# A change to a kernel

A Trainium2 kernel in raw Bass. Each change is traced through the code before it is run; then its result is given, and at the end why.

## The inputs

From the reference program:

~~~python
kernel_name = 'mk_flamingo_gated_d2_seqx_r2_d05e49'
~~~

The reference program's inputs, by name, type and shape:

~~~text
x: float32 [2, 2048, 512]
ctx_1024: float32 [2, 77, 512]
mask_BxS2_bf0: bool [2, 77]
g_xattn: float32 [2]
g_ffn: float32 [2]
L0_xattn_W: float32 [512, 512]
L0_xattn_b: float32 [512]
L0_ffn_w_up: float32 [2048, 512]
L0_ffn_w_down: float32 [512, 2048]
L1_xattn_Wq: float32 [512, 512]
L1_xattn_bq: float32 [512]
L1_xattn_Wkv: float32 [512, 1024]
L1_xattn_bkv: float32 [1024]
L1_xattn_Wout: float32 [512, 512]
L1_xattn_bout: float32 [512]
L1_ffn_gate_w: float32 [2048, 512]
L1_ffn_up_w: float32 [2048, 512]
L1_ffn_down_w: float32 [512, 2048]
L1_ffn_s_in: float32 [1]
L1_ffn_s_in_down: float32 [1]
~~~

## The kernel

This version passes the check below. Parts that the changes do not touch are left out, as marked.

~~~python
import numpy as np
import concourse.bass as bass
from concourse import mybir
from contextlib import ExitStack
F32, F16, BF16, F8 = mybir.dt.float32, mybir.dt.float16, mybir.dt.bfloat16, mybir.dt.float8e4
U8, U16, U32 = mybir.dt.uint8, mybir.dt.uint16, mybir.dt.uint32
ALU = mybir.AluOpType
ACT = mybir.ActivationFunctionType
AX = mybir.AxisListType
P = 128
B, S, D = 2, 2048, 512
M = 77
F = 2048
KD = D // P
KF = F // P
TILES = 4
T = TILES * P
GROUPS = B * S // T
HEADS, HD = 16, 32
HC = P // HD
NC = HEADS // HC
BLOCK = 16
PIECES = F * D // (P * F)
# ... lines 24 to 27 left out
FP4_PIECES = [(n, i) for n in range(3) for i in range(PIECES)]
QUANT_PARTS = 5
START1 = (0, 1, 6, 7)
STATS1_AT = {2: (2,), 3: (3,)}
# ... lines 32 to 37 stand in the diff
UP_AT = {T2_AT + 1 + i: i for i in range(UPS_A)}
VAR4_AT = TILES * NC + 1
# ... lines 40 to 65 left out
TAIL_PARTS = ((0, 1), (2,), (3,), (4,))
PREP_SLOTS = SLOT_STATS1
# ... lines 68 to 99 stand in the diff
            return sb(name, [P, n], F32)
        gate_in, tg = cols("gate_in", 4), cols("tg", 4)
# ... lines 102 to 108 left out
        x_sc, x_g, h_sc, h_g, half_cg, kap, kd, cg, kap_s, hs_sc, hs_g = (each[:, i:i + 1] for i in range(11))
        xin = sb("xin", [P, TILES, D], F32)
        xb = sb("xb", [P, TILES, D], F32)
        x3 = sb("x3", [P, TILES, D], F32)
        xt = [sb(f"xt{i}", [P, KD, T], F16) for i in range(2)]
        region = sb("region", [P, 2 * KF * T], F16)
# ... lines 115 to 121 left out
        def f32_at(at, n):
            return region[:, at:at + 2 * n].bitcast(F32)
# ... lines 124 to 134 stand in the diff
        assert at <= 2 * half - 2 * D
        g32 = sb("g32", [P, 2, T], F32)
        sq, acc = sb("sq", [P, T], F32), sb("acc", [P, T], F32)
        on3 = acc[:, :]
# ... lines 139 to 144 left out
        rn, nm1, rs1, rr1 = (cols(n, TILES) for n in ("rn", "nm1", "rs1", "rr1"))
        ms, rms, rr2 = (cols(n, TILES) for n in ("ms", "rms", "rr2"))
# ... lines 147 to 153 stand in the diff
        spare = pair[:, :, :].rearrange("p r f -> p (r f)").bitcast(F32)
        xqt = sb("xqt", [P, TILES, KD, P], BF16)
        hqt = sb("hqt", [P, KF, P], BF16)
        th = sb("th", [P, 2, D], F32)
        NB = F // BLOCK
        amax, sc, ex, sr = (cols(n, NB) for n in ("amax", "sc", "ex", "sr"))
# ... lines 160 to 192 stand in the diff
        sm = {n: ctx.enter_context(nc.semaphore("p_" + n)) for n in names}
        sg = {n: ctx.enter_context(nc.semaphore("g_" + n)) for n in per}
        def tile_at(n, lag):
            t, c = divmod(n - lag, NC)
            return t if c == NC - 1 and 0 <= t < TILES else None
# ... lines 198 to 210 stand in the diff
        @block.sync
# ... lines 212 to 219 stand in the diff
                name = f"loaded_piece{m % 2}"
                w = (gate_w, up_w, down_w)[n]
                if n < 2:
                    load(dst.rearrange("p (c d) -> p c d", c=TILES),
                         w.rearrange("(c p) d -> p c d", p=P)[:, TILES * i:TILES * (i + 1), :], name)
                else:
# ... lines 226 to 231 stand in the diff
                load(dst[:, :], src, "loaded_small")
            sp.sem_inc(sg["stored"], ahead["stored"])
            load(wkv_s, chunks(wkv, KD), "loaded_kv")
# ... lines 235 to 241 stand in the diff
                load(stage_dn[i].rearrange("p (k d) -> p k d", k=KF // 2),
# ... lines 243 to 250 stand in the diff
                    sp.wait_ge(sm["ctx_done"], 2)
                else:
                    sp.wait_ge(sm["wmax_part"], m - 1)
                load_piece(piece_in[m % 2], n, i, m)
# ... lines 255 to 267 stand in the diff
                    want(sp, made, g, CHUNKS * (t + 1))
                    if t >= 2 and i == 0:
                        want(sp, "dn", g, t - 1)
                    sp.dma_start_transpose(ht[i][:, t % 2], hn[i][:, t % 2]).then_inc(sg[done], 16)
            for m, (n, i) in enumerate(FP4_PIECES):
                if m < 2:
                    sp.wait_ge(sm["wmax_part"], len(FP4_PIECES) - 1 + m)
                else:
                    sp.wait_ge(sm["piece_read"], m - 1)
# ... lines 277 to 279 left out
                if m in HT_AFTER:
                    turn_ht(0, HT_AFTER[m])
# ... lines 282 to 289 stand in the diff
                    want(sp, "xqt", g, 16)
                sp.dma_start_transpose(xqt[:, 2 * h:2 * h + 2].rearrange("p t k c -> p (t k) c"),
                                       hq[:, 2 * h * D:2 * (h + 1) * D]).then_inc(sg["xqt"], 16)
            def turn_h(g, t):
# ... lines 294 to 296 left out
                sp.dma_start_transpose(hqt[:, :, :], hq[:, :]).then_inc(sg["hqt"], 16)
            def turn_last(g, a):
                want(sp, "hq", g, TILES + a)
                want(sp, "gu", g)
                sp.dma_start_transpose(last_t[:, a * KF // 2:(a + 1) * KF // 2, :],
                                       hq[:, 2 * a * D:2 * (a + 1) * D]).then_inc(sm[f"last_turn{a}"], 16)
            def store(g, b):
                want(sp, "out4", g, 2 * b + 2)
                sp.dma_start(out_g_ap[g, b], x3[:, 2 * b:2 * b + 2, :]).then_inc(sg["stored"], 16)
            def turns(g, g1, g2):
# ... lines 307 to 312 left out
                if g1 is not None:
# ... lines 314 to 327 stand in the diff
                    for a in range(2):
# ... lines 329 to 334 left out
        def _(pool):
            eng = nc.gpsimd
            eng.memset(ident[:, :], 0.0).then_inc(sm["pool_step"], 1)
            eng.memset(powers[:, 0, :], -0.5).then_inc(sm["pool_step"], 1)
            eng.memset(powers[:, 1, :], 0.5).then_inc(sm["pool_step"], 1)
            pool.wait_ge(sm["pool_step"], 3)
# ... lines 341 to 343 left out
            eng.tensor_tensor(w_o[1][:, :, :], spare_w, w_o[0][:, :, :], ALU.subtract).then_inc(sm["wout_lo"], 1)
            pool.wait_ge(sm["tern_part"], 2)
            eng.tensor_tensor(wsum[:, 1:2], wsum[:, 1:2], wsum[:, 2:3], ALU.add).then_inc(sm["pool_step"], 1)
            pool.wait_ge(sm["pool_step"], 4)
# ... lines 348 to 351 left out
            def root(stage, g):
                want(pool, f"var{stage}", g)
                eng.tensor_tensor(rstd[:, 0, :], ve[:, 0, :], powers[:, 0, :], ALU.pow).then_inc(sg[f"rstd{stage}"], 1)
            def root1(g, a):
# ... lines 356 to 370 stand in the diff
                for s in range(UP_SLOTS):
                    t, n = divmod(s, CHUNKS)
                    ns = slice(n * D, (n + 1) * D)
# ... lines 374 to 376 left out
                    eng.tensor_tensor(hn[1][:, t % 2, ns], g32[:, s % 2, :], hn[0][:, t % 2, ns],
                                      ALU.subtract).then_inc(sg["hl"], 1)
# ... lines 379 to 400 left out
        def _(act):
# ... lines 402 to 432 left out
            def up(g, s):
# ... lines 434 to 440 left out
                eng.activation(hn[0][:, t % 2, n * D:(n + 1) * D], bank[s % 2][:, :], ACT.Gelu).then_inc(sg["hh"], 1)
                want(act, "g32", g, s + 1)
                eng.activation(sq[:, :], g32[:, s % 2, :], ACT.Square,
                               accum_out=ssq[:, t, n:n + 1]).then_inc(sg["sq"], 1)
            def tanh4(g, u):
# ... lines 446 to 457 stand in the diff
                    want(act, "ql", g, c - 1)
                eng.activation(q32[:, c % 2, :], bank[2 + c % 2][:, :], ACT.Identity,
                               bias=bq[:, c:c + 1]).then_inc(sg["q32"], 1)
                eng.activation(qt[0][:, c, :], bank[2 + c % 2][:, :], ACT.Identity,
                               bias=bq[:, c:c + 1]).then_inc(sg["qh"], 1)
# ... lines 463 to 474 stand in the diff
                    m = n - 2
# ... lines 476 to 483 stand in the diff
                if t is not None:
                    want(act, "ott", g, t + 1)
                    if t:
                        want(act, "out3", g, t)
                    eng.activation(ot[0], bank[3][:, :].rearrange("p (k t) -> p k t", k=KD),
                                   ACT.Copy).then_inc(sg["oth"], 1)
# ... lines 490 to 519 left out
        def _(dve):
            eng = nc.vector
            steps = [0]
            def done(ins):
                steps[0] += 1
                ins.then_inc(sm["dve_step"], 1)
            def settle():
                dve.wait_ge(sm["dve_step"], steps[0])
            def split(hi, lo, src):
# ... lines 529 to 543 stand in the diff
                                       b0[:, c:c + 1], None, ALU.add))
            settle()
            eng.memset(th[0:1, 0, 0:1], 0.0).then_inc(sm["ctx_done"], 1)
# ... lines 547 to 554 left out
            done(eng.tensor_copy(crow[0:1], hi2[0:1]))
            dve.wait_ge(sm["loaded_q"], 16)
# ... lines 557 to 563 stand in the diff
                settle()
                split(vals0[0][:, b, :], vals0[1][:, b, :], sq[0:M, :])
                settle()
# ... lines 567 to 575 stand in the diff
            for c in range(NC):
                done(eng.tensor_scalar(kt, bank[c // 2][:, 256 * (c % 2):256 * (c % 2) + B * M], bk[:, c:c + 1], HD ** -0.5,
                                       ALU.add, ALU.mult))
                settle()
                for i in range(2):
                    for j in range(HC):
                        rows = slice(HD * j, HD * (j + 1))
# ... lines 583 to 585 left out
                        else:
                            done(eng.tensor_tensor(keys1[1][rows, :, c, j, :], src, keys1[0][rows, :, c, j, :], ALU.subtract))
                    settle()
# ... lines 589 to 595 stand in the diff
                dve.wait_ge(sm[name], 16 * len(stages))
# ... lines 597 to 623 left out
            def norm(stage, g, src, tiles=range(TILES)):
                want(dve, f"rstd{stage}", g, 1 + tiles[0] // 2 if stage == 1 else None)
                scale = rstd[:, 0, :]
                if stage == 2:
# ... lines 628 to 636 left out
                    scale = rn[:, :]
                for t in tiles:
                    eng.tensor_scalar(xn[:, t, :], src[:, t, :], mv[:, 0, t, 0:1], scale[:, t:t + 1],
                                      ALU.subtract, ALU.mult).then_inc(sg[f"xn{stage}"], 1)
            def x_lo(stage, g, t):
                want(dve, f"xh{stage}", g, t + 1)
                sl = slice(t * P, (t + 1) * P)
# ... lines 644 to 656 stand in the diff
                        norm_stats(1, g, (2, 3))
# ... lines 658 to 665 left out
                if (u := tile1_at(n, 4)) is not None:
                    want(dve, "p1h", g, u + 1)
                    eng.tensor_tensor(pt1[1][:, u % 2, :], bank[u % 2][0:M, P:2 * P], pt1[0][:, u % 2, :],
                                      ALU.subtract).then_inc(sg["p1l"], 1)
# ... lines 670 to 728 left out
            def quantise(src, scale, gain, parts, last, piece=None, tiles=range(TILES)):
                nt = len(tiles)
                bs, fs = (slice(tiles[0] * n, (tiles[0] + nt) * n) for n in (NB // 4, D))
                peaks, sc_, ex_, sr_ = (a[:, bs] for a in (amax, sc, ex, sr))
# ... lines 733 to 739 stand in the diff
                if 0 in parts:
                    done(eng.tensor_reduce(peaks, blocks, AX.X, ALU.max, apply_absolute_value=True))
# ... lines 742 to 759 left out
                if 4 in parts:
# ... lines 761 to 763 left out
                    eng.tensor_tensor(hq_pairs, pairs, wide, ALU.mult).then_inc(last, 1)
# ... lines 765 to 772 left out
                quantise(src, x_sc[:, :], x_g[:, :], parts, sg["xq"], tiles=(2 * a, 2 * a + 1))
# ... lines 774 to 789 stand in the diff
                    if t:
                        want(dve, "hqt", g, 16 * t)
# ... lines 792 to 794 left out
            def out4(g, t, b=7):
                want(dve, "dn4", g, t + 1)
                eng.scalar_tensor_tensor(x3[:, t, :], bank[b][:, :], kd[:, :], x3[:, t, :], ALU.mult,
                                         ALU.add).then_inc(sg["out4"], 1)
            def prepare(m, q):
                n, i = FP4_PIECES[m]
                if q == PREPS[0][1]:
                    if i == 0:
                        block_scales(kept_w[n], th[:, 0, :], th[:, 1, :], kept_w[n], scale_w[n],
# ... lines 804 to 811 stand in the diff
                eng.tensor_reduce(nm3[:, n % 2, :], bank[4 + n % 2][:, 0:HC * M].rearrange("p (h m) -> p h m", h=HC),
                                  AX.X, ALU.max, negate=True).then_inc(sg["nm3"], 1)
            def attend(g, n):
                t = tile_at(n, 5)
                if t is not None:
# ... lines 817 to 838 stand in the diff
                    eng.tensor_tensor(ot[1], bank[3][:, :].rearrange("p (k t) -> p k t", k=KD), ot[0],
                                      ALU.subtract).then_inc(sg["otl"], 1)
                t = tile_at(n, 9)
                if t is not None:
# ... lines 843 to 845 left out
                    eng.scalar_tensor_tensor(x3[:, t, :], bank[3][:, :], tg[:, 1:2], xb[:, t, :],
                                             ALU.mult, ALU.add).then_inc(sg["x3"], 1)
# ... lines 848 to 935 left out
                eng.tensor_reduce(wmax[:, n:n + 1], kept_w[n], AX.X, ALU.max).then_inc(sm["wmax_all"], 1)
# ... lines 937 to 959 left out
            scalar(h_g[:, :], kap[:, :], SHRINK, ALU.mult)
# ... lines 961 to 968 stand in the diff
            g = GROUPS - 1
# ... lines 970 to 1002 left out
        def _(pe):
            mm, tr = nc.tensor.matmul, nc.tensor.transpose
            def product(out, pairs):
                for n, (lhs, rhs) in enumerate(pairs):
                    last = mm(out, lhs, rhs, start=(n == 0), stop=(n == len(pairs) - 1))
                return last
            pe.wait_ge(sm["loaded_w0t"], 2 * 16)
            for c in range(KD):
                cs = slice(c * P, (c + 1) * P)
                last = product(bank[6 + c // 2][:, 256 * (c % 2):256 * (c % 2) + B * M],
                               [(w0t_s[:, k, cs], ct[:, k, :]) for k in range(KD)])
            last.then_inc(sm["ctx_psum"], 1)
            pe.wait_ge(sm["loaded_w0"], 16)
            pe.wait_ge(sm["ctx_done"], 1)
            for c in range(KD):
                product(bank[2 + c // 2][:, 256 * (c % 2):256 * (c % 2) + B * M],
# ... lines 1019 to 1028 stand in the diff
            last.then_inc(sm["ctx_psum"], 1)
            pe.wait_ge(sm["tern_done"], 3)
# ... lines 1031 to 1038 stand in the diff
                    want(pe, "x1", g, t + 3)
                elif stage == 3:
                    want(pe, "hh", g)
                for k in range(KD):
                    last = tr(state_bank(stage, t)[:, k * P:(k + 1) * P], xn[:, t, k * P:(k + 1) * P], ident[:, :])
                last.then_inc(sg[f"tr{stage}"], 1)
            def stage1(g, n):
                if (u := tile1_at(n, 2)) is not None:
                    b = u // 2
                    want(pe, "xl1", g, u + 1)
                    sl = slice(u * P, (u + 1) * P)
# ... lines 1050 to 1088 left out
            def down(g, t, q, first, halves=(0, 1)):
# ... lines 1090 to 1095 left out
                for f in [4 * q + 2 * h + j for h in halves for j in range(2)]:
                    for i in range(2):
                        last = mm(bank[2 + t % 2][:, :], ht[i][:, t % 2, f, :], w_dn[:, f, :],
                                  start=(f == 0 and i == 0), stop=(f == KF - 1 and i == 1))
                if q == 3 and 1 in halves:
# ... lines 1101 to 1124 stand in the diff
                if q == 0:
                    want(pe, "qh", g + 1)
                    want(pe, "hqt", g)
                for k in range(4 * q, 4 * q + 4):
                    last = mm(bank[3][:, :], hqt[:, k, :], w_down[:, k, :], start=(k == 0), stop=(k == KF - 1))
                if q == 3:
                    last.then_inc(sg["dn4"], 1)
# ... lines 1132 to 1141 left out
            def scores(g, n):
# ... lines 1143 to 1148 left out
                if n >= 2:
                    want(pe, "p3", g, n - 1)
# ... lines 1151 to 1158 stand in the diff
                if 4 <= n <= TILES * NC + 3:
# ... lines 1160 to 1184 stand in the diff
                    want(pe, "on3", g, t + 1)
# ... lines 1186 to 1189 left out
                    for k in range(KD):
                        last = tr(bank[3][:, k * P:(k + 1) * P], on3[:, k * P:(k + 1) * P], ident[:, :])
                    last.then_inc(sg["ott"], 1)
# ... lines 1193 to 1228 left out
                    if s4 is not None and s in DOWN4_LAST:
                        down4(s4, DOWN4_LAST[s])
# ... lines 1231 to 1238 stand in the diff
            g = GROUPS - 1
            phase_a(g, None)
# ... lines 1241 to 1246 left out
            for k in range(KF):
                if k % (KF // 2) == 0:
                    pe.wait_ge(sm[f"last_turn{2 * k // KF}"], 16)
                last = mm(bank[7][:, :], last_t[:, k, :], w_down[:, k, :], start=(k == 0), stop=(k == KF - 1))
            last.then_inc(sg["dn4"], 1)
def kernel(x, ctx_1024, mask_BxS2_bf0, g_xattn, g_ffn, L0_xattn_W, L0_xattn_b, L0_ffn_w_up, L0_ffn_w_down,
# ... lines 1253 to 1256 left out
    def rows(a, n):
        return np.broadcast_to(a, (n,) + a.shape)
    def by_chunk(a):
        return a.reshape(KD, P).T
    ctx_1024 = np.asarray(ctx_1024)
# ... lines 1262 to 1268 stand in the diff
        w_up_t=np.asarray(L0_ffn_w_up).T, w_dn_t=np.asarray(L0_ffn_w_down).T,
        wq=L1_xattn_Wq, bq_c=by_chunk(np.asarray(L1_xattn_bq)),
        wkv=L1_xattn_Wkv, bk_c=by_chunk(bkv[:D]), bv_r=rows(bkv[D:], M),
# ... lines 1272 to 1282 left out
~~~

## The check

Each version is built for the chip and then run in the instruction-level simulator with its race detector on. The run must end, and the outputs must be finite and agree with the reference within bounds. A version can fail by a data race, a semaphore race, a deadlock, NaN or inf, wrong values, a read of memory that it has not written, or a refusal by the build. The simulator fills memory that was never written with NaN and refuses most reads of bytes that still belong to an earlier tile.

## Change 1, to the kernel above

~~~diff
--- before.py
+++ after.py
@@ -32,6 +32,7 @@
 NORM1_AT = 5
 LATE_QUANT, LATE_DOWN, LATE_OUT = 2, (4, 5, 6, 7), 8
 VAR2_AT = START1[-1] + 7
+STATS1_STEP = max(STATS1_AT)
 NORM2_AT = VAR2_AT + 2
 T2_AT = NORM2_AT + 1
 UPS_A = 8
@@ -68,32 +69,33 @@
 PREPS = [(m, q) for m in range(len(FP4_PIECES)) for q in range(2, QUANT_PARTS)]
 PREP_AT = {s: PREPS[len(PREPS) * s // PREP_SLOTS:len(PREPS) * (s + 1) // PREP_SLOTS] for s in range(PREP_SLOTS)}
 POOL_MS = {UPS_A + 5: 0, UP_SLOTS: 1}
-ROOT4_AFTER = UPS_A - 4
+ROOT4_AFTER = UPS_A - 2
 HT_AFTER = {3: 0, 4: 1, 6: 2, 8: 3}
+WT_AT = [16 * (TILES * min(m, 2 * PIECES) + max(m - 2 * PIECES, 0)) for m in range(len(FP4_PIECES) + 1)]
+WT_DONE = WT_AT[-1]
 RADD = bass.bass_isa.ReduceOp.add
 RMAX = bass.bass_isa.ReduceOp.max
-def build(nc, x, ctx_t, ctx_n, mask, gates, s_in_r, w0, w0_t, b0_c, w_up_t, w_dn_t, wq, bq_c, wkv, bk_c,
+def build(nc, x, ctx_t, ctx_n, mask, mask_t, gates, s_in_r, w0, w0_t, b0_c, w_up_t, w_dn_t, wq, bq_c, wkv, bk_c,
           bv_r, wout, bout_r, gate_w, up_w, down_w, out):
     with ExitStack() as ctx:
         def sb(name, shape, dt):
             return ctx.enter_context(nc.sbuf_tensor(name, shape, dt))
         w_up = sb("w_up", [P, KD, F], F8)
         w_dn = sb("w_dn", [P, KF, D], F8)
-        w_gate = sb("w_gate", [P, KF, D], BF16)
-        w_gup = sb("w_gup", [P, KF, D], BF16)
+        w_gate = sb("w_gate", [P, KD, F], BF16)
+        w_gup = sb("w_gup", [P, KD, F], BF16)
         w_down = sb("w_down", [P, KF, D], BF16)
         w_q = [sb(f"w_q{i}", [P, KD, D], F16) for i in range(2)]
         w_o = [sb(f"w_o{i}", [P, KD, D], F16) for i in range(2)]
         keys0 = [sb(f"keys0{i}", [P, KD, B, M], F16) for i in range(2)]
         vals0 = [sb(f"vals0{i}", [M, B, D], F16) for i in range(2)]
         keys1 = [sb(f"keys1{i}", [P, B, NC, HC, M], F16) for i in range(2)]
-        vals1 = [sb(f"vals1{i}", [M, B, D], F16) for i in range(2)]
+        vals1 = [sb(f"vals1{i}", [M, B, HEADS, HD + 1], F16) for i in range(2)]
         row_one = sb("row_one", [P, P], F16)
         crow = sb("crow", [P, B, M], F16)
-        row_one_b = sb("row_one_b", [P, P], BF16)
-        mrow = sb("mrow", [P, B, HC, M], BF16)
         borow = sb("borow", [P, D], F16)
         ident = sb("ident", [P, P], F32)
+        ident_h = sb("ident_h", [P, P], F16)
         ones = sb("ones", [P, 1], F32)
         powers = sb("powers", [P, 2, TILES], F32)
         def cols(name, n):
@@ -124,11 +126,12 @@
         qt = [region[:, i * KD * T:(i + 1) * KD * T].rearrange("p (c t) -> p c t", c=NC) for i in range(2)]
         q32 = f32_at(2 * KD * T, 2 * T).rearrange("p (r t) -> p r t", r=2)
         at = 2 * KD * T + 4 * T
-        pt3 = [region[:, at + i * 2 * HC * P:at + (i + 1) * 2 * HC * P].rearrange("p (r h t) -> p r h t", r=2, h=HC)
-               for i in range(2)]
+        pt3 = region[:, at:at + 4 * HC * P].rearrange("p (r i h t) -> p r i h t", r=2, i=2, h=HC)
         xn = f32_at(half, TILES * D).rearrange("p (t d) -> p t d", t=TILES)
         at = half + 2 * TILES * D
         p3 = f32_at(at, 2 * HC * M).rearrange("p (r h m) -> p r h m", r=2, h=HC)
+        at += 4 * HC * M
+        ph3 = region[:, at:at + 4 * HC * M].rearrange("p (r i h m) -> p r i h m", r=2, i=2, h=HC)
         at += 4 * HC * M
         ot = [region[:, 2 * half - (2 - i) * D:2 * half - (1 - i) * D].rearrange("p (k t) -> p k t", k=KD)
               for i in range(2)]
@@ -147,7 +150,8 @@
         ssq = sb("ssq", [P, TILES, CHUNKS], F32)
         ve2, sdev = sb("ve2", [P, 2, TILES], F32), sb("sdev", [P, 2, TILES], F32)
         nm3 = sb("nm3", [P, 2, HC], F32)
-        rs3, rr3 = sb("rs3", [P, 2, HEADS], F32), cols("rr3", HEADS)
+        rr3 = cols("rr3", HEADS)
+        keep_t, counts, ctm_mean = cols("keep_t", B), cols("counts", B), sb("ctm_mean", [P, KD, B], F32)
         hid = sb("hid", [P, F], F32)
         pair = sb("pair", [P, 2, F], F16)
         code_all, hq = pair[:, 0, :], pair[:, 1, :].bitcast(BF16)
@@ -160,33 +164,35 @@
         sc_b = sb("sc_b", [P, 2 * NB], BF16)
         flat_down, flat_hqt = (a[:, :, :].rearrange("p a d -> p (a d)") for a in (w_down, hqt))
         last_t = xqt[:, :, :, :].rearrange("p t k c -> p (t k) c")
-        xqt_all = xqt[:, :, :, :].rearrange("p t k c -> p (t k c)")
         xqt_rows = xqt[:, :, :, :].rearrange("p t k c -> p t (k c)")
         NW = PIECES * NB
         kept_w = [a[:, at:at + 2 * NW].bitcast(F32) for a, at in ((flat_down, 0), (flat_down, 2 * NW), (flat_hqt, 0))]
         scale_w = [a[:, at:at + 2 * NW] for a, at in ((flat_down, 4 * NW), (flat_down, 6 * NW), (flat_hqt, 2 * NW))]
         kept = [kept_w[n][:, i * NB:(i + 1) * NB] for n, i in FP4_PIECES]
         scale_b = [scale_w[n][:, 2 * i * NB:2 * (i + 1) * NB] for n, i in FP4_PIECES]
-        piece_codes = (hq[:, :], xqt_all)
         piece_in = (hid[:, :], x3[:, :, :].rearrange("p t d -> p (t d)"))
         ct = xb[:, 0:2, :].rearrange("p a d -> p (a d)")[:, 0:KD * B * M].rearrange("p (k n) -> p k n", k=KD)
         et = g32[:, :, :].rearrange("p a d -> p (a d)")[:, 0:KD * B * M].rearrange("p (k n) -> p k n", k=KD)
-        mask_b = xqt_rows[0:1, 2, :].bitcast(U8)[:, 0:B * M].rearrange("p (b m) -> p b m", b=B)
+        mask_b = xqt_rows[:, 2, :].bitcast(U8)[:, 0:B * M].rearrange("p (b m) -> p b m", b=B)
+        mask_c = xqt_rows[0:M, 2, :].bitcast(U8)[:, B * M:B * M + B]
+        keep = xqt_rows[:, 3, :].bitcast(F32)[:, 0:B * M].rearrange("p (b m) -> p b m", b=B)
+        ctm = hqt[:, :, :].rearrange("p a d -> p (a d)").bitcast(F32)[:, 0:KD * B * M].rearrange(
+            "p (k n) -> p k n", k=KD)
         w0_s = stage_w[:, 0:2048].rearrange("p (k d) -> p k d", k=KD)
         w0t_s = stage_w[:, 2048:4096].rearrange("p (k d) -> p k d", k=KD)
         wkv_s = stage_w[:, 4096:8192].rearrange("p (k d) -> p k d", k=KD)
         spare_w = spare.rearrange("p (k d) -> p k d", k=KD)
         hid_w = hid[:, :].rearrange("p (k d) -> p k d", k=KD)
         bank = [ctx.enter_context(nc.psum_tensor(f"bank{i}", [P, D], F32)) for i in range(8)]
-        names = ("pool_step pool_const dve_step loaded_small loaded_w0 loaded_w0t loaded_b0 loaded_kv loaded_q "
+        names = ("pool_step pool_split pool_const dve_step loaded_small loaded_mask mask_done loaded_w0 loaded_w0t loaded_b0 loaded_kv loaded_q "
                  "loaded_o loaded_up loaded_dn loaded_piece0 loaded_piece1 split wout_hi wout_lo ctx_psum ctx_done tern_part tern_done wsum_all "
-                 "wmax_part wmax_all piece_read piece_codes wt_even wt_odd last_turn0 last_turn1 tanh_done").split()
-        per = dict(xin0=16, xin1=16, var1=2, var2=1, var3=1, var4=2, rstd1=2, rstd2=1, rstd3=1, rstd4=2,
+                 "wmax_part wmax_all piece_read piece_codes wt_done last_turn0 last_turn1 tanh_done").split()
+        per = dict(xin=32, var1=2, var2=1, var3=1, var4=2, rstd1=2, rstd2=1, rstd3=1, rstd4=2,
                    xn1=4, xn2=4, xn3=4, tr1=4, tr2=4, tr3=4, xh1=4, xh2=4, xh3=4, xl1=4, xl2=4, xl3=4,
                    sc1=4, nm1=4, ex1=4, p1t=4, p1h=4, p1l=4, o1=4, x1=4,
                    up=16, g32=16, hh=16, hl=16, sq=16, ms=2, rms=2, ht_even=64, ht_odd=64, dn=4, x2=4,
                    qp=4, q32=4, qh=4, ql=4, sc3=16, nm3=16, p3=16, p3t=16, p3h=16,
-                   p3l=16, o3=16, on3=4, ott=4, oth=4, otl=4, out3=4, x3=4,
+                   ps3=16, o3=16, on3=4, ott=4, oth=4, otl=4, out3=4, x3=4,
                    xq=2, xqt=32, gu=16, th=16, gate=16, hg=16, hid=16, hq=4, hqt=64, dn4=4,
                    out4=4, stored=32)
         ahead = dict(stored=per["stored"])
@@ -198,13 +204,19 @@
         def tile1_at(n, lag):
             return START1.index(n - lag) if n - lag in START1 else None
         def state_bank(stage, t):
-            return bank[t % 2 + (4 if stage == 2 and t >= 2 else 0)]
+            return bank[(0, 1, 4, 6)[t] if stage == 2 else t % 2]
         def want_ht(eng, g, t):
             want(eng, ("ht_even", "ht_odd")[t % 2], g, 32 * (t // 2 + 1))
         def want(eng, name, g, k=None):
             eng.wait_ge(sg[name], g * per[name] + (per[name] if k is None else k) + ahead.get(name, 0))
-        def gu_bank(u, i):
-            return 4 + (2 * u + i) % 3
+        o3_bank = (bank[2], bank[7])
+        def o3_heads(c):
+            n = HC * (HD + 1)
+            return o3_bank[c // 2][:, n * (c % 2):n * (c % 2 + 1)].rearrange("p (h e) -> p h e", h=HC)
+        def o3_half(i):
+            return o3_bank[i][:, 0:2 * HC * (HD + 1)].rearrange("p (h e) -> p h e", h=2 * HC)
+        def turned3(m):
+            return bank[6][0:M, :].bitcast(F16).rearrange("p (i h t) -> p i h t", i=2, h=HC)
         x_g_ap = x.rearrange("b (g t p) d -> g b p t d", t=TILES // B, p=P)
         out_g_ap = out.rearrange("b (g t p) d -> g b p t d", t=TILES // B, p=P)
         block = ctx.enter_context(nc.Block())
@@ -212,8 +224,9 @@
         def _(sp):
             def load(dst, src, name):
                 sp.dma_start(dst, src).then_inc(sm[name], 16)
-            def load_x(g, b):
-                sp.dma_start(xin[:, 2 * b:2 * b + 2, :], x_g_ap[g, b]).then_inc(sg[f"xin{b}"], 16)
+            def load_x(g):
+                for b in range(B):
+                    sp.dma_start(xin[:, 2 * b:2 * b + 2, :], x_g_ap[g, b]).then_inc(sg["xin"], 16)
             def chunks(w, k):
                 return w.rearrange("(k p) d -> p k d", k=k)
             def load_piece(dst, n, i, m):
@@ -226,6 +239,8 @@
                     load(dst, w[i * P:(i + 1) * P, :], name)
             load(ct.rearrange("p k (b m) -> p k b m", b=B), ctx_t.rearrange("(k p) b m -> p k b m", p=P), "loaded_w0t")
             load(w0t_s, chunks(w0_t, KD), "loaded_w0t")
+            load(mask_b, mask, "loaded_mask")
+            load(mask_c, mask_t, "loaded_mask")
             load(b0[:, :], b0_c, "loaded_b0")
             load(w0_s, chunks(w0, KD), "loaded_w0")
             for dst, src in ((gate_in, gates), (s_in, s_in_r), (bq, bq_c), (bk, bk_c)):
@@ -235,7 +250,6 @@
             load(x3[0:M, 0:2, :], ctx_n, "loaded_kv")
             load(x3[0:M, 2, :], bv_r, "loaded_kv")
             load(x3[0:2, 3, :], bout_r, "loaded_kv")
-            load(mask_b, mask, "loaded_kv")
             load(hid_w, chunks(wq, KD), "loaded_q")
             load(spare.rearrange("p (k d) -> p k d", k=KD), chunks(wout, KD), "loaded_o")
             for i in range(2):
@@ -243,8 +257,7 @@
                      chunks(w_dn_t, KF)[:, i * KF // 2:(i + 1) * KF // 2, :], "loaded_dn")
             sp.wait_ge(sm["ctx_psum"], 3)
             load(stage_w.rearrange("p (k f) -> p k f", k=KD), chunks(w_up_t, KD), "loaded_up")
-            for b in range(B):
-                load_x(0, b)
+            load_x(0)
             sp.wait_ge(sm["split"], 1)
             for m, (n, i) in enumerate(FP4_PIECES):
                 if m < 2:
@@ -255,13 +268,13 @@
             def turn(m):
                 n, i = FP4_PIECES[m]
                 sp.wait_ge(sm["piece_codes"], m + 1)
-                done = ("wt_even", "wt_odd")[m % 2]
                 if n == 2:
-                    sp.dma_start_transpose(w_down[:, :, i * P:(i + 1) * P], piece_codes[m % 2]).then_inc(sm[done], 16)
+                    sp.dma_start_transpose(w_down[:, :, i * P:(i + 1) * P], hq[:, :]).then_inc(sm["wt_done"], 16)
                 else:
-                    sp.dma_start_transpose((w_gate, w_gup)[n][:, TILES * i:TILES * (i + 1), :]
-                                           .rearrange("p c (k j) -> p (c k) j", j=P),
-                                           piece_codes[m % 2]).then_inc(sm[done], 16)
+                    for t in range(TILES):
+                        c = TILES * i + t
+                        sp.dma_start_transpose((w_gate, w_gup)[n][:, :, c * P:(c + 1) * P],
+                                               hq[:, t * D:(t + 1) * D]).then_inc(sm["wt_done"], 16)
             def turn_ht(g, t):
                 done = ("ht_even", "ht_odd")[t % 2]
                 for i, made in enumerate(("hh", "hl")):
@@ -282,8 +295,7 @@
             for m in (-2, -1):
                 turn(len(FP4_PIECES) + m)
             want(sp, "x2", 0)
-            for b in range(B):
-                load_x(1, b)
+            load_x(1)
             def turn_x(g, h):
                 want(sp, "xq", g, h + 1)
                 if h:
@@ -314,14 +326,11 @@
                     turn_ht(g1, 2)
                     turn_ht(g1, 3)
                 turn_h(g, 1)
-                if g2 is not None:
-                    want(sp, "x2", g1, 2)
-                    load_x(g2, 0)
+                store(g, 0)
                 turn_h(g, 2)
                 if g2 is not None:
                     want(sp, "x2", g1)
-                    load_x(g2, 1)
-                store(g, 0)
+                    load_x(g2)
                 if g1 is not None:
                     turn_h(g, 3)
                 else:
@@ -356,15 +365,29 @@
                 want(pool, "var1", g, a + 1)
                 ts = slice(2 * a, 2 * a + 2)
                 eng.tensor_tensor(rstd[:, 0, ts], ve[:, 0, ts], powers[:, 0, ts], ALU.pow).then_inc(sg["rstd1"], 1)
+            def root2(g):
+                want(pool, "var2", g)
+                eng.tensor_tensor(sdev[:, :, :], ve2[:, :, :], powers[:, :, :], ALU.pow).then_inc(sg["rstd2"], 1)
+            def split3(g, n):
+                want(pool, "p3", g, n + 1)
+                if n >= 2:
+                    want(pool, "p3t", g, n - 1)
+                eng.tensor_copy(ph3[:, n % 2, 0], p3[:, n % 2]).then_inc(sm["pool_split"], 1)
+                pool.wait_ge(sm["pool_split"], TILES * NC * g + n + 1)
+                eng.tensor_tensor(ph3[:, n % 2, 1], p3[:, n % 2], ph3[:, n % 2, 0],
+                                  ALU.subtract).then_inc(sg["ps3"], 1)
             def root4(g, a):
                 want(pool, "var4", g, a + 1)
                 eng.tensor_tensor(rstd[:, 1, 2 * a:2 * a + 2], ve[:, 1, 2 * a:2 * a + 2], powers[:, 0, 0:2],
                                   ALU.pow).then_inc(sg["rstd4"], 1)
             def phase_a(g3, g1):
-                if g1 is not None:
-                    root1(g1, 1)
-                    want(pool, "var2", g1)
-                    eng.tensor_tensor(sdev[:, :, :], ve2[:, :, :], powers[:, :, :], ALU.pow).then_inc(sg["rstd2"], 1)
+                for n in range(TILES * NC):
+                    if g1 is not None and n == STATS1_STEP:
+                        root1(g1, 1)
+                    if g1 is not None and n == VAR2_AT:
+                        root2(g1)
+                    if g3 is not None:
+                        split3(g3, n)
                 if g3 is not None:
                     root4(g3, 0)
             def phase_b(g, s4):
@@ -446,12 +469,12 @@
                 want(act, "gate", g, u + 1)
                 if u >= 2:
                     want(act, "hid", g, u - 1)
-                eng.activation(th[:, u % 2, :], bank[gu_bank(u, 0)][:, :], ACT.Tanh, scale=half_cg[:, :]).then_inc(sg["th"], 1)
+                eng.activation(th[:, u % 2, :], bank[4][:, :], ACT.Tanh, scale=half_cg[:, :]).then_inc(sg["th"], 1)
             def silu4(g, u):
                 want(act, "gate", g, u + 1)
                 if u >= 2:
                     want(act, "hid", g, u - 1)
-                eng.activation(th[:, u % 2, :], bank[gu_bank(u, 0)][:, :], ACT.Silu, scale=cg[:, :]).then_inc(sg["th"], 1)
+                eng.activation(th[:, u % 2, :], bank[4][:, :], ACT.Silu, scale=cg[:, :]).then_inc(sg["th"], 1)
             def query(g, c):
                 want(act, "qp", g, c + 1)
                 if c >= 2:
@@ -463,12 +486,10 @@
             def powers_of(g, n):
                 want(act, "nm3", g, n + 1)
                 if n >= 2:
-                    want(act, "p3t", g, n - 1)
-                t, c = divmod(n, NC)
+                    want(act, "ps3", g, n - 1)
                 for j in range(HC):
-                    h = HC * c + j
                     last = eng.activation(p3[:, n % 2, j, :], bank[4 + n % 2][:, j * M:(j + 1) * M], ACT.Exp,
-                                          bias=nm3[:, n % 2, j:j + 1], accum_out=rs3[:, t % 2, h:h + 1])
+                                          bias=nm3[:, n % 2, j:j + 1])
                 last.then_inc(sg["p3"], 1)
             def attend(g, n):
                 if 2 <= n <= TILES * NC + 1:
@@ -476,8 +497,7 @@
                     want(act, "p3t", g, m + 1)
                     if m >= 2:
                         want(act, "o3", g, m - 1)
-                    eng.activation(pt3[0][0:M, m % 2], bank[6 + m % 2][0:M, :].rearrange("p (h t) -> p h t", h=HC),
-                                   ACT.Copy).then_inc(sg["p3h"], 1)
+                    eng.activation(pt3[0:M, m % 2], turned3(m), ACT.Copy).then_inc(sg["p3h"], 1)
                 if 0 < n < TILES * NC:
                     powers_of(g, n)
                 t = tile_at(n, 6)
@@ -529,15 +549,37 @@
                 done(eng.tensor_copy(hi, src))
                 settle()
                 done(eng.tensor_tensor(lo, src, hi, ALU.subtract))
-            for a in (row_one, crow, borow, keys1[0], keys1[1], mrow, row_one_b):
+            for a in (row_one, crow, borow, keys1[0], keys1[1]):
                 done(eng.memset(a[:], 0.0))
             done(eng.memset(ones[:, :], 1.0))
             settle()
             done(eng.memset(row_one[0:2, :], 1.0))
-            done(eng.memset(row_one_b[0:1, :], 1.0))
             dve.wait_ge(sm["loaded_b0"], 16)
             for i in range(2):
                 done(eng.tensor_copy(b0_two[:, :, i], b0[:, :]))
+            dve.wait_ge(sm["loaded_mask"], 2 * 16)
+            done(eng.tensor_scalar(keep, mask_b, -1.0, 1.0, ALU.mult, ALU.add))
+            done(eng.tensor_scalar(keep_t[0:M, :], mask_c, -1.0, 1.0, ALU.mult, ALU.add))
+            settle()
+            done(eng.tensor_reduce(counts[:, :], keep, AX.X, ALU.add))
+            settle()
+            done(eng.reciprocal(counts[:, :], counts[:, :]))
+            dve.wait_ge(sm["loaded_w0t"], 2 * 16)
+            ctm_b, ct_b = (a.rearrange("p k (b m) -> p k b m", b=B) for a in (ctm, ct))
+            keep_k = keep.unsqueeze(1).to_broadcast([P, KD, B, M])
+            mean_k = ctm_mean[:, :, :].unsqueeze(3).to_broadcast([P, KD, B, M])
+            done(eng.tensor_tensor(ctm_b, ct_b, keep_k, ALU.mult))
+            settle()
+            done(eng.tensor_reduce(ctm_mean[:, :, :], ctm_b, AX.X, ALU.add))
+            settle()
+            done(eng.tensor_tensor(ctm_mean[:, :, :], ctm_mean[:, :, :],
+                                   counts[:, :].unsqueeze(1).to_broadcast([P, KD, B]), ALU.mult))
+            settle()
+            done(eng.tensor_tensor(ctm_b, ct_b, mean_k, ALU.subtract))
+            settle()
+            done(eng.tensor_tensor(ctm_b, ctm_b, keep_k, ALU.mult))
+            settle()
+            eng.tensor_tensor(ctm_b, ctm_b, mean_k, ALU.add).then_inc(sm["mask_done"], 1)
             dve.wait_ge(sm["ctx_psum"], 1)
             for c in range(KD):
                 done(eng.tensor_scalar(et[:, c, :], bank[6 + c // 2][:, 256 * (c % 2):256 * (c % 2) + B * M],
@@ -557,7 +599,7 @@
             done(eng.tensor_copy(w_q[0][:, :, :], hid_w))
             settle()
             eng.tensor_tensor(w_q[1][:, :, :], hid_w, w_q[0][:, :, :], ALU.subtract).then_inc(sm["split"], 1)
-            dve.wait_ge(sm["loaded_kv"], 5 * 16)
+            dve.wait_ge(sm["loaded_kv"], 4 * 16)
             dve.wait_ge(sm["tanh_done"], 1)
             for b in range(B):
                 done(eng.tensor_scalar(sq[0:M, :], x3[0:M, b, :], tg[0:M, 0:1], None, ALU.mult))
@@ -567,9 +609,8 @@
             split(xqt_rows[0:2, 0, :].bitcast(F16), borow[0:2, :], x3[0:2, 3, :])
             settle()
             done(eng.tensor_copy(borow[0:1, :], xqt_rows[0:1, 0, :].bitcast(F16)))
-            for h in range(HC):
-                done(eng.tensor_scalar(mrow[0:1, :, h, :], mask_b, -3e38, 10.0, ALU.mult, ALU.mult))
-            settle()
+            dve.wait_ge(sm["pool_const"], 1)
+            done(eng.tensor_copy(ident_h[:, :], ident[:, :]))
             dve.wait_ge(sm["ctx_psum"], 3)
             dve.wait_ge(sm["loaded_small"], 4 * 16)
             kt = acc[:, 0:B * M]
@@ -589,7 +630,13 @@
             for b in range(B):
                 done(eng.tensor_tensor(sq[0:M, :], bank[4 + b][0:M, :], x3[0:M, 2, :], ALU.add))
                 settle()
-                split(vals1[0][:, b, :], vals1[1][:, b, :], sq[0:M, :])
+                done(eng.tensor_scalar(sq[0:M, :], sq[0:M, :], keep_t[0:M, b:b + 1], None, ALU.mult))
+                settle()
+                split(vals1[0][:, b, :, 0:HD], vals1[1][:, b, :, 0:HD],
+                      sq[0:M, :].rearrange("p (h e) -> p h e", h=HEADS))
+                done(eng.tensor_copy(vals1[0][:, b, :, HD:HD + 1],
+                                     keep_t[0:M, b:b + 1].unsqueeze(1).to_broadcast([M, HEADS, 1])))
+                done(eng.memset(vals1[1][:, b, :, HD:HD + 1], 0.0))
                 settle()
             eng.memset(th[0:1, 0, 0:1], 0.0).then_inc(sm["ctx_done"], 1)
             for n, i, w, name, stages in ((1, 1, w_dn, "loaded_dn", stage_dn), (2, 0, w_up, "loaded_up", [stage_w])):
@@ -644,13 +691,12 @@
                 eng.tensor_tensor(xt[1][:, :, sl], state_bank(stage, t)[:, :].rearrange("p (k t) -> p k t", k=KD),
                                   xt[0][:, :, sl], ALU.subtract).then_inc(sg[f"xl{stage}"], 1)
             def stats1(g):
-                want(dve, "xin0", g)
+                want(dve, "xin", g)
                 for t in (0, 1):
                     tile_stats(1, g, xin, t)
                 norm_stats(1, g, (0, 1))
             def stage1(g, n):
                 if n in STATS1_AT:
-                    want(dve, "xin1", g)
                     for t in STATS1_AT[n]:
                         tile_stats(1, g, xin, t)
                     if STATS1_AT[n][-1] == TILES - 1:
@@ -733,7 +779,7 @@
                 sc_b_ = sc_b[:, 2 * bs.start:2 * bs.stop]
                 if piece is not None:
                     sr_, sc_b_ = kept[piece], scale_b[piece]
-                code, hq_ = code_all[:, fs], (hq if piece is None else piece_codes[piece % 2])[:, fs]
+                code, hq_ = code_all[:, fs], hq[:, fs]
                 tops = src.bitcast(BF16).rearrange("p (n two) -> p n two", two=2)[:, :, 1]
                 blocks = src.rearrange("p (b j) -> p b j", j=BLOCK)
                 nb = NB // 4 * nt
@@ -774,16 +820,16 @@
             def hidden(g, u, buf=hid):
                 n = u % 4
                 want(dve, "th", g, u + 1)
-                eng.scalar_tensor_tensor(th[:, u % 2, :], th[:, u % 2, :], 1.0, bank[gu_bank(u, 0)][:, :], ALU.add,
+                eng.scalar_tensor_tensor(th[:, u % 2, :], th[:, u % 2, :], 1.0, bank[4][:, :], ALU.add,
                                          ALU.mult).then_inc(sg["hg"], 1)
                 want(dve, "hg", g, u + 1)
                 want(dve, "gu", g, u + 1)
-                eng.tensor_tensor(buf[:, n * D:(n + 1) * D], th[:, u % 2, :], bank[gu_bank(u, 1)][:, :], ALU.mult).then_inc(sg["hid"], 1)
+                eng.tensor_tensor(buf[:, n * D:(n + 1) * D], th[:, u % 2, :], bank[5][:, :], ALU.mult).then_inc(sg["hid"], 1)
             def hidden_last(g, u, buf):
                 n = u % 4
                 want(dve, "th", g, u + 1)
                 want(dve, "gu", g, u + 1)
-                eng.tensor_tensor(buf[:, n * D:(n + 1) * D], th[:, u % 2, :], bank[gu_bank(u, 1)][:, :], ALU.mult).then_inc(sg["hid"], 1)
+                eng.tensor_tensor(buf[:, n * D:(n + 1) * D], th[:, u % 2, :], bank[5][:, :], ALU.mult).then_inc(sg["hid"], 1)
             def quant4(g, t, parts, buf=hid):
                 want(dve, "hid", g, 4 * t + 4)
                 if QUANT_PARTS - 1 in parts:
@@ -804,8 +850,8 @@
                                      wsc[:, n:n + 1], wg[:, n:n + 1])
                     j = len(FP4_PIECES) + m
                     dve.wait_ge(sm[f"loaded_piece{m % 2}"], 16 * (j // 2 + 1))
-                if q == QUANT_PARTS - 1 and m >= 2:
-                    dve.wait_ge(sm[("wt_even", "wt_odd")[m % 2]], 16 * (m // 2))
+                if q == QUANT_PARTS - 1 and m:
+                    dve.wait_ge(sm["wt_done"], WT_AT[m])
                 quantise(piece_in[m % 2], None, None, [q], sm["piece_codes"], m)
             def row_max(g, n):
                 want(dve, "sc3", g, n + 1)
@@ -817,22 +863,18 @@
                     want(dve, "o3", g, NC * t + NC)
                     if t:
                         want(dve, "ott", g, t)
-                    eng.tensor_tensor(on3[:, :].rearrange("p (h e) -> p h e", h=HEADS),
-                                      bank[2][:, :].rearrange("p (h e) -> p h e", h=HEADS),
-                                      rr3[:, :].unsqueeze(2).to_broadcast([P, HEADS, HD]),
-                                      ALU.mult).then_inc(sg["on3"], 1)
+                    hh = HEADS // 2
+                    for i in range(2):
+                        done(eng.reciprocal(rr3[:, i * hh:(i + 1) * hh], o3_half(i)[:, :, HD]))
+                    settle()
+                    heads = on3[:, :].rearrange("p (h e) -> p h e", h=HEADS)
+                    for i in range(2):
+                        last = eng.tensor_tensor(heads[:, i * hh:(i + 1) * hh], o3_half(i)[:, :, 0:HD],
+                                                 rr3[:, i * hh:(i + 1) * hh].unsqueeze(2).to_broadcast([P, hh, HD]),
+                                                 ALU.mult)
+                    last.then_inc(sg["on3"], 1)
                 if 2 <= n < TILES * NC:
                     row_max(g, n)
-                if 3 <= n <= TILES * NC + 2:
-                    m = n - 3
-                    want(dve, "p3h", g, m + 1)
-                    eng.tensor_tensor(pt3[1][0:M, m % 2], bank[6 + m % 2][0:M, :].rearrange("p (h t) -> p h t", h=HC),
-                                      pt3[0][0:M, m % 2], ALU.subtract).then_inc(sg["p3l"], 1)
-                t = tile_at(n, 3)
-                if t is not None:
-                    want(dve, "p3", g, NC * t + NC)
-                    done(eng.reciprocal(rr3[:, :], rs3[:, t % 2, :]))
-                    settle()
                 t = tile_at(n, 7)
                 if t is not None:
                     want(dve, "oth", g, t + 1)
@@ -961,8 +1003,7 @@
             scalar(kd[:, :], inv[:, 2:3], tg[:, 3:4], ALU.mult)
             phase_b(0, None)
             dve.wait_ge(sm["piece_read"], len(FP4_PIECES))
-            for turned in ("wt_even", "wt_odd"):
-                dve.wait_ge(sm[turned], 16 * len(FP4_PIECES) // 2)
+            dve.wait_ge(sm["wt_done"], WT_DONE)
             for g in range(GROUPS - 1):
                 phase_a(g, g + 1)
                 phase_b(g + 1, g)
@@ -1019,10 +1060,11 @@
                         [(w0_s[:, k, c * P:(c + 1) * P], et[:, k, :]) for k in range(KD)])
             product(bank[6][0:2, 0:B * M],
                     [(b0_two[:, k, :], et[:, k, :]) for k in range(KD)]).then_inc(sm["ctx_psum"], 1)
-            pe.wait_ge(sm["loaded_kv"], 5 * 16)
+            pe.wait_ge(sm["loaded_kv"], 4 * 16)
+            pe.wait_ge(sm["mask_done"], 1)
             for c in range(NC):
                 product(bank[c // 2][:, 256 * (c % 2):256 * (c % 2) + B * M],
-                        [(wkv_s[:, k, c * P:(c + 1) * P], ct[:, k, :]) for k in range(KD)])
+                        [(wkv_s[:, k, c * P:(c + 1) * P], ctm[:, k, :]) for k in range(KD)])
             for b in range(B):
                 last = product(bank[4 + b][0:M, :],
                                [(ct[:, k, b * M:(b + 1) * M], wkv_s[:, k, D:2 * D]) for k in range(KD)])
@@ -1031,8 +1073,10 @@
             def x_t(stage, g, t):
                 want(pe, f"xn{stage}", g, t + 1)
                 if t >= 2 and stage == 2:
-                    if g:
+                    if g and t == 2:
                         want(pe, "p3", g - 1)
+                    elif g:
+                        want(pe, "p3h", g - 1)
                 elif t >= 2:
                     want(pe, *(("x1", g, t - 1) if stage == 1 else (f"xl{stage}", g, t - 1)))
                 elif stage == 2:
@@ -1101,24 +1145,20 @@
                     last.then_inc(sg["dn"], 1)
             def gate_up(g, u):
                 t, n = divmod(u, 4)
-                for i, w in enumerate((w_gate, w_gup)):
-                    if i == 0 and u >= 2:
-                        want(pe, "hid", g, u - 1)
-                    if i == 1 and u:
-                        want(pe, "th" if g == GROUPS - 1 else "hg", g, u)
+                ns = slice(n * D, (n + 1) * D)
+                for i, (w, read) in enumerate(((w_gate, "hg"), (w_gup, "hid"))):
+                    if u:
+                        want(pe, "th" if read == "hg" and g == GROUPS - 1 else read, g, u)
                     if n == 0 and t % 2 == 0 and i == 0:
                         want(pe, "xqt", g, 16 * (t // 2 + 1))
                     if u == 0 and i == 0:
                         want(pe, "p3", g)
                         if g + 1 < GROUPS:
                             want(pe, "xl2", g + 1)
-                    if u == 1 and i == 0:
-                        want(pe, "p3l", g)
-                    last = product(bank[gu_bank(u, i)][:, :].rearrange("p (c j) -> p c j", j=P),
-                                   [(xqt[:, t, k, :], w[:, 4 * n:4 * n + 4, k * P:(k + 1) * P]) for k in range(KD)])
+                    last = product(bank[4 + i][:, :], [(xqt[:, t, k, :], w[:, k, ns]) for k in range(KD)])
                     last.then_inc(sg["gate" if i == 0 else "gu"], 1)
             def down4(g, t):
-                want(pe, *(("out4", g, t) if t else ("p3l", g)))
+                want(pe, *(("out4", g, t) if t else ("on3", g)))
                 want(pe, "hqt", g, 16 * (t + 1))
                 product(bank[7][:, :], [(hqt[:, k, :], w_down[:, k, :]) for k in range(KF)]).then_inc(sg["dn4"], 1)
             def late_down(g, q):
@@ -1151,8 +1191,8 @@
                 sl = slice(t * P, (t + 1) * P)
                 k_hi, k_lo = (a[:, b, c].rearrange("p h m -> p (h m)") for a in keys1)
                 product(bank[4 + n % 2][:, 0:HC * M],
-                        [(qt[0][:, c, sl], k_hi), (qt[0][:, c, sl], k_lo), (qt[1][:, c, sl], k_hi),
-                         (row_one_b[:, :], mrow[:, b].rearrange("p h m -> p (h m)"))]).then_inc(sg["sc3"], 1)
+                        [(qt[0][:, c, sl], k_hi), (qt[0][:, c, sl], k_lo),
+                         (qt[1][:, c, sl], k_hi)]).then_inc(sg["sc3"], 1)
             def attend(g, n):
                 if 2 <= n < TILES * NC:
                     scores(g, n)
@@ -1160,25 +1200,25 @@
                     m = n - 4
                     t, c = divmod(m, NC)
                     b = t // 2
-                    want(pe, "p3l", g, m + 1)
+                    want(pe, "p3h", g, m + 1)
                     if c == 0 and t:
                         want(pe, "on3", g, t)
+                    if m == 2 and g:
+                        want(pe, "out4", g - 1, TILES - 1)
                     for j in range(HC):
                         h = HC * c + j
-                        es = slice(h * HD, (h + 1) * HD)
-                        last = product(bank[2][:, es], [(pt3[0][0:M, m % 2, j, :], vals1[0][:, b, es]),
-                                                        (pt3[0][0:M, m % 2, j, :], vals1[1][:, b, es]),
-                                                        (pt3[1][0:M, m % 2, j, :], vals1[0][:, b, es])])
+                        last = product(o3_heads(c)[:, j, :], [(pt3[0:M, m % 2, 0, j, :], vals1[0][:, b, h, :]),
+                                                              (pt3[0:M, m % 2, 0, j, :], vals1[1][:, b, h, :]),
+                                                              (pt3[0:M, m % 2, 1, j, :], vals1[0][:, b, h, :])])
                     last.then_inc(sg["o3"], 1)
                 if 2 <= n <= TILES * NC + 1:
                     m = n - 2
-                    want(pe, "p3", g, m + 1)
-                    if m >= 2:
-                        want(pe, "p3l", g, m - 1)
-                    elif m == 1 and g:
-                        want(pe, "out4", g - 1, TILES - 1)
-                    for j in range(HC):
-                        last = tr(bank[6 + m % 2][0:M, j * P:(j + 1) * P], p3[:, m % 2, j, :], ident[:, :])
+                    want(pe, "ps3", g, m + 1)
+                    if m:
+                        want(pe, "p3h", g, m)
+                    for i in range(2):
+                        for j in range(HC):
+                            last = tr(turned3(m)[:, i, j, :], ph3[:, m % 2, i, j, :], ident_h[:, :])
                     last.then_inc(sg["p3t"], 1)
                 t = tile_at(n, 6)
                 if t is not None:
@@ -1231,8 +1271,7 @@
             phase_a(None, 0)
             phase_b(0, None)
             pe.wait_ge(sm["piece_codes"], len(FP4_PIECES))
-            for turned in ("wt_even", "wt_odd"):
-                pe.wait_ge(sm[turned], 16 * len(FP4_PIECES) // 2)
+            pe.wait_ge(sm["wt_done"], WT_DONE)
             for g in range(GROUPS - 1):
                 phase_a(g, g + 1)
                 phase_b(g + 1, g)
@@ -1262,7 +1301,7 @@
     bkv = np.asarray(L1_xattn_bkv)
     arrays = dict(
         x=x, ctx_t=ctx_1024.transpose(2, 0, 1), ctx_n=ctx_1024.transpose(1, 0, 2),
-        mask=np.asarray(mask_BxS2_bf0)[None],
+        mask=rows(np.asarray(mask_BxS2_bf0), P), mask_t=np.asarray(mask_BxS2_bf0).T,
         gates=rows(np.concatenate([np.asarray(g_xattn), np.asarray(g_ffn)]), P),
         s_in_r=rows(np.concatenate([np.asarray(L1_ffn_s_in), np.asarray(L1_ffn_s_in_down)]), P),
         w0=L0_xattn_W, w0_t=np.asarray(L0_xattn_W).T, b0_c=by_chunk(np.asarray(L0_xattn_b)),
~~~

### Trace

1. Hunks in order.
- Constants: `STATS1_STEP`=3, `ROOT4_AFTER`=6, `WT_AT`, `WT_DONE`.
- Buffers: `w_gate`/`w_gup` become [P,KD,F]; `vals1` gains a column; `ident_h`, `ph3`, `keep_t`, `counts`, `ctm_mean` new; `pt3` is one view; `mask_b`, `mask_c`, `keep` in `xqt`; `ctm` in `hqt`.
- Semaphores: `xin0`/`xin1` merge to `xin`=32; `wt_even`/`wt_odd` merge to `wt_done`; new `pool_split`, `loaded_mask`, `mask_done`, `ps3`.
- Banks: stage 2 uses 0,1,4,6; o3 uses 2 and 7; `turned3` is bank 6 as F16; gate and up fixed on 4 and 5.
- Sync: mask loads, `load_x(g)`, `turn`, `store(g, 0)` moved earlier.
- Pool: `root2`, `split3`, looped `phase_a`.
- Act: no `accum_out`; one copy of `turned3`.
- DVE: mask preparation, `ident_h`, `vals1`, `stats1`, `prepare`, on3 from the sum column.
- PE: `ctm` for keys, `x_t`, `gate_up`, `down4`, scores, o3, F16 transposes.
- Host: `mask` broadcast, `mask_t`.

2. `wt_done`. PIECES = 2048·512/(128·2048) = 4, so 12 pieces. `WT_AT[m]` = 64m for m≤8, then 528, 544, 560, 576. `turn(m)` issues 4 DMAs for m<8 (64) and one after (16): total 576 = `WT_DONE`. Can `WT_AT[m]` be met by `turn(m)`'s own increments? `turn(m)` waits `piece_codes >= m + 1`, which DVE raises in the quantise after `dve.wait_ge(sm["wt_done"], WT_AT[m])`. Every wait is thus the full count issued so far, and it also guards the single `hq` against overwrite. Shape: `hq[:, t*D:(t+1)*D]` is [128,512] into [128,4,128], c running 0..15 over F.

3. Deadlock in the prelude? Sync issues `turn(10)` and `turn(11)` after the loop, so `turn(m)` seems to lag two pieces; lines 277 to 279 are left out. On that reading iteration m+1 waits `piece_read >= m`, then issues `turn(m-1)`, and DVE's part 4 of piece m needs that turn. `piece_read` is a separate semaphore from `piece_codes`; its raising line in `quantise` is left out. `HT_AFTER` puts `turn_ht(0, 0)` after iteration 3, behind `hh`/`hl` waits; a cycle would need those to depend on DVE progress past part 4 of piece 3, whose turn(2) comes in iteration 4, after `turn_ht(0, 0)`. PREPS has 36 entries; part 4 of piece 3 is entry 11. The value of `PREP_SLOTS` and the waits of `up` are not printed, so this cycle cannot be formed from the lines shown.

4. `xin`. Both DMAs add 16; the only wait is `want(dve, "xin", g)` = 32(g+1). The load for g2 follows `want(sp, "x2", g1)`, which follows DVE's use of the earlier load. GROUPS = 8; the last wait is 256. The removed `xin1` wait in `stage1` is covered because `stats1(g)` waits for the full 32 on the same engine. The Trainium skill, "DMA: Bandwidth & Descriptors", warns of partial counts on a shared semaphore; none is used here.

5. Mask preparation. `mask_b` is bytes 0..153 and `mask_c` bytes 154..155 of row 2, disjoint; DVE waits 32 on `loaded_mask`. `keep` is 154 floats of 256 in row 3. `ctm` is 4·154 = 616 floats of 1024 in `hqt`. Each dependent step has `settle()`; the reciprocal of `counts` is settled by the `settle()` after the first `ctm_b` product. PE waits `mask_done`. `kept_w[2]` reuses `hqt` later: piece loads wait `ctx_done >= 2`, raised after `ctx_psum >= 3`, after PE's key matmuls. `mask_c`'s DMA has a last dim of 2 bytes from a host array; the Trainium skill gives only a descriptor cost for it.

6. Values of the mask scheme. Masked columns of `ctm` become the mean of kept columns, so their scores never exceed the kept maximum. `vals1` rows are scaled by `keep_t`, and column HD holds `keep_t`, so the sum omits masked keys. A batch with every key masked would give `counts`=0 and inf; the input draw is not printed. All 33 columns of both `vals1` are written before `ctx_done`, with `settle()` at the end of each b.

7. `ident_h`. DVE waits `pool_const >= 1` (its raising lines 341 to 343 are left out), copies, and later settles before `ctx_done` 2; PE's first use is far downstream of `tern_done`. The Trainium skill, "PSUM — Partial Sum Buffer", says a transpose writes the input dtype, in aligned pairs of 2-byte slots: each output starts at a multiple of 128 elements with 128 unit-step elements. The input `ph3` offsets are element aligned.

8. `split3` chain, n = 0, 2, 15. Pool waits `p3 >= n+1`, and `p3t >= n-1` before overwriting `ph3[n%2]`. `pool_split` reaches 16g+n+1, its own last increment. Act overwrites `p3[n%2]` after `ps3 >= n-1`; the subtract followed the copy's completion. PE transposes m after `ps3 >= m+1` and `p3h >= m`, which frees bank 6. Act's copy m waits `p3t >= m+1` and `o3 >= m-1`. `pt3` is 2048 elements, as the two old halves; `ph3` adds 1232, ending at half+4096+2464, under the assert's half+15360.

9. Bank 6 across uses. m=0 has no `p3h` wait. Earlier readers: stage 2 tile 3 (`xl2` of group g, earlier by the `gate_up` wait `xl2 g+1` or by PE's dependence chain in phase_b) and the previous group's last copy, which PE saw through o3 m=15 waiting `p3h`=16. `x_t` stage 2, t=3 waits `p3h` of g−1 in full; T2_AT = 17 is the step of the last transpose (m=15), and where t=3 sits relative to it is in lines left out. If t=3 were issued before that transpose, PE would hang; t=2 and 3 plausibly come later, since t=2 already needed the full `p3`.

10. Banks 2 and 7. Each chunk takes 132 columns, two chunks 264 of 512. Groups are sequential, so one `start` clears no open group. Tile t's first write waits `on3 >= t`. `on3` increments on the second multiply only; the first is earlier on DVE's in-order queue and reads bank 2, and the reciprocals are settled. Bank 7 at m=2 waits `out4` of g−1 to 3 (tiles 0..2 on bank 7; tile 3 goes through `late_down` on bank 3). `down4` t=0 waits the full `on3`.

11. Banks 4 and 5. Gate u waits `hg >= u` (`th` for the last group); `hg` u−1 followed `th`, so Act and DVE never share bank 4 at once. Up u waits `hid >= u`. At u=0, `p3` full implies `nm3` reads of banks 4 and 5 are done, and `xl2` covers stage 2's bank 4.

12. Pool order. `root1(g1, 1)` at n=3 waits `var1`, raised by DVE at step 3; `root2` at n=VAR2_AT=14, inside range(16), waits `var2`. DVE step 14 needs nothing from `split3(14)`: PE needs `ps3` 15 only at step 16. With g3 None both roots still run. `ROOT4_AFTER`'s use is left out.

13. `store(g, 0)` waits `out4 >= 2`, which needs `hqt` turns 0 and 1, both issued earlier. `turn_h(g, 2)` now sits behind it; `out4` tile 1 is issued on DVE at a slot not printed, and it would hang behind something waiting on `hqt` 48.

14. Weighing. No fault is certain from the printed lines. Open possibilities, first met first: the builder's view of the F16 transpose into a bitcast bank, a prelude hang (step 3), ordering hangs (steps 9, 13). The riskiest new access is the reuse of bank 6, closed by `want(pe, "p3h", g, m)` and `want(pe, "p3h", g - 1)`. The forecast is a pass.

Verdict before the run: it passes the check (chance of passing: 62 in 100).

### Result

The version passed the check.

## Why change 1 passed

A near version failed with a data race:

~~~text
PsumBankConflict: PSUM bank conflict (core 0): DVE READ(bank5) and the earlier PE WRITE(bank5) both use PSUM bank 5, partitions 0-31, and nothing orders them: the earlier instruction is PE instruction #638 and engine DVE is only synchronized with PE instructions through #626.
Prior Instruction I-9834 :  PE Matmult out=[dt.float32@bank5_set+479:[[512, 128], [1, 33]]] in=[dt.float16@vals10_set+495:[[1056, 77], [1, 33]], dt.float16@region_set+8064:[[16384, 77], [1, 128]]] start_tensor_calc=False stop_tensor_calc=True tile_size=(128, 128) tile_position=(0, 0)  update:S[g_o3]++1
[cut]
~~~

From that version to this one (the hunks that bear on the fault; 3 others are left out):

~~~diff
--- before.py
+++ after.py
@@ -210,9 +210,12 @@
         def want(eng, name, g, k=None):
             eng.wait_ge(sg[name], g * per[name] + (per[name] if k is None else k) + ahead.get(name, 0))
+        o3_bank = (bank[2], bank[7])
         def o3_heads(c):
-            flat = bank[2][:, HC * (HD + 1) * c:HC * (HD + 1) * (c + 1)] if c < NC - 1 else bank[5][:, D - HC * (HD + 1):D]
-            return flat.rearrange("p (h e) -> p h e", h=HC)
+            n = HC * (HD + 1)
+            return o3_bank[c // 2][:, n * (c % 2):n * (c % 2 + 1)].rearrange("p (h e) -> p h e", h=HC)
+        def o3_half(i):
+            return o3_bank[i][:, 0:2 * HC * (HD + 1)].rearrange("p (h e) -> p h e", h=2 * HC)
         def turned3(m):
-            return bank[6 + m % 2][0:M, :].bitcast(F16).rearrange("p (i h t) -> p i h t", i=2, h=HC)
+            return bank[6][0:M, :].bitcast(F16).rearrange("p (i h t) -> p i h t", i=2, h=HC)
         x_g_ap = x.rearrange("b (g t p) d -> g b p t d", t=TILES // B, p=P)
         out_g_ap = out.rearrange("b (g t p) d -> g b p t d", t=TILES // B, p=P)
@@ -1157,5 +1159,5 @@
                     last.then_inc(sg["gate" if i == 0 else "gu"], 1)
             def down4(g, t):
-                want(pe, *(("out4", g, t) if t else ("p3h", g)))
+                want(pe, *(("out4", g, t) if t else ("on3", g)))
                 want(pe, "hqt", g, 16 * (t + 1))
                 product(bank[7][:, :], [(hqt[:, k, :], w_down[:, k, :]) for k in range(KF)]).then_inc(sg["dn4"], 1)
@@ -1202,4 +1204,6 @@
                     if c == 0 and t:
                         want(pe, "on3", g, t)
+                    if m == 2 and g:
+                        want(pe, "out4", g - 1, TILES - 1)
                     for j in range(HC):
                         h = HC * c + j
@@ -1211,8 +1215,6 @@
                     m = n - 2
                     want(pe, "ps3", g, m + 1)
-                    if m >= 2:
-                        want(pe, "p3h", g, m - 1)
-                    elif m == 1 and g:
-                        want(pe, "out4", g - 1, TILES - 1)
+                    if m:
+                        want(pe, "p3h", g, m)
                     for i in range(2):
                         for j in range(HC):
~~~

The extra sum column makes o3 4·132 = 528 floats per tile, more than one bank's 512. The near version put chunk 3 at `bank[5][:, D - HC * (HD + 1):D]`, columns 380 to 511 of a score bank.

The message names the last o3 matmul of that chunk: offset 479 = 380 + 3·33, `vals10` offset 495 = head 15. On PE, `scores` of an odd n writes bank 5, and 4·3 = 12 o3 matmuls follow, matching #626 to #638. The reader is likely `row_max`, which reads columns 0 to 307 after waiting on `sc3` alone. The columns are disjoint, but the Trainium skill, "PSUM — Partial Sum Buffer", states that two engines on one bank and quadrant collide even at different addresses. The message applies the same rule.

This version sets `o3_bank = (bank[2], bank[7])` and frees bank 7 by fixing `turned3` on bank 6. `row_max` keeps its `sc3` wait, which suffices because o3 stays out of banks 4 and 5. `want(pe, "out4", g - 1, TILES - 1)` at m == 2 and `down4`'s wait on `on3` order bank 7; `want(pe, "p3h", g, m)` orders bank 6. The chip was not run.

The trace in hindsight. Step 10 decided it, closing banks 2 and 7; step 14 ranked bank 6 riskiest, while the near version broke on o3's placement.

Step 8 is false at "the assert's half+15360". With `region` at 16384 elements, half is 8192 (its definition is left out), so the limit is 15360 in all, or half+7168. The end at half+6560 fits by 608.

Steps 3, 7, 9 and 13, and step 10's tile-3 routing, rested on left-out lines. The pass settles, for the simulator, the hangs of steps 3, 9 and 13, the build's acceptance of the F16 transpose, and that no batch in this draw gave `counts` = 0.

To carry over. When a change moves a matmul output into spare columns of a PSUM bank already in use, list every ScalarE or VectorE access to that bank and quadrant and check that each is ordered against the new write, as a semaphore does here; disjoint columns do not order them.
